# A change to a kernel

A Trainium2 kernel in raw Bass. Each change is traced through the code before it is run; then its result is given, and at the end why.

## The inputs

From the reference program:

~~~python
kernel_name = 'mk_xattn_ffn_d2_seqx_r8_412e62'
~~~

The reference program's inputs, by name, type and shape:

~~~text
x: float32 [8, 128, 256]
ctx_2048: float32 [8, 128, 256]
L0_xattn_encoding: float32 [2, 1, 1, 256, 8]
L0_xattn_Wq: float32 [128, 128]
L0_xattn_bq: float32 [128]
L0_xattn_Wk: float32 [128, 128]
L0_xattn_bk: float32 [128]
L0_xattn_Wv: float32 [128, 128]
L0_xattn_bv: float32 [128]
L0_xattn_Wm: float32 [128, 128]
L0_xattn_bm: float32 [128]
L0_ffn_router_weight: float32 [16, 256]
L0_ffn_e_bias: float32 [16]
L0_ffn_w_up: float32 [16, 256, 128]
L0_ffn_w_down: float32 [16, 128, 256]
L0_ffn_shared_up: float32 [256, 512]
L0_ffn_shared_down: float32 [512, 256]
L1_xattn_Wq: float32 [256, 256]
L1_xattn_Wk: float32 [256, 256]
L1_xattn_Wv: float32 [256, 256]
L1_ffn_W: float32 [256, 256]
L1_ffn_bias: float32 [256]
L1_ffn_rw1: float32 [64, 256]
L1_ffn_rb1: float32 [64]
L1_ffn_rw2: float32 [32, 64]
L1_ffn_rb2: float32 [32]
L1_ffn_A: float32 [16, 16, 256]
L1_ffn_B: float32 [16, 256, 16]
L1_ffn_gates: float32 [16]
~~~

## The kernel

This version passes the check below. Parts that the changes do not touch are left out, as marked.

~~~python
from contextlib import ExitStack
import numpy as np
import concourse.bass as bass
from concourse import mybir
F32 = mybir.dt.float32
BF16 = mybir.dt.bfloat16
I32 = mybir.dt.int32
ALU = mybir.AluOpType
ACT = mybir.ActivationFunctionType
AX_X = mybir.AxisListType.X
P = 128
NB = 8
D = 256
HD = 8
LN_EPS = 1e-5
RMS_EPS = 1e-6
SCALE = HD ** -0.5
TERMS = 6
ROWS = 64
MAX_ROW = 46
VROW = 40
QUADS = 4
SETS = 3
PAIRS = 8
NE = 16
INTER = 128
SHARED = 512
NCH = NE + SHARED // INTER
TOK = NB * P
HALF = TOK // 2
RH = 64
RSQRT_GUESS = 0x5F3759DF
class Steps:
    def __init__(self, eng, sem):
        self.eng, self.sem, self.base, self.n = eng, sem, 0, 0
    def then(self, ins):
        self.n += 1
        ins.then_inc(self.sem, 1)
        self.eng.wait_ge(self.sem, self.base + self.n)
    def enter(self, i, per):
        self.start, self.per, self.base, self.n = self.base + self.n, per, self.base + self.n + i * per, 0
    def leave(self, times):
        assert self.n == self.per, self.n
        self.base, self.n = self.start + times * self.per, 0
def build(nc, t, out):
    with ExitStack() as ctx:
        def sb(name, shape, dt=F32):
            return ctx.enter_context(nc.sbuf_tensor(name, shape, dt))
        def sem(name):
            return ctx.enter_context(nc.semaphore(name))
        psum = ctx.enter_context(nc.psum_tensor("psum", [P, 8, 512], F32))
        xall = sb("xall", [P, NB, D])
# ... lines 53 to 67 left out
        qk_rest = sb("qk_rest", [P, 2, D])
        parts = [sb(f"parts{i}", [P, 2, 3, D], BF16) for i in range(2)]
        qstk = [sb(f"qstk{i}", [P, PAIRS, D], BF16) for i in range(SETS)]
        kstk = [sb(f"kstk{i}", [P, PAIRS, D], BF16) for i in range(SETS)]
        mx = sb("mx", [P, 2, 2, 8])
        mneg = sb("mneg", [P, 2, 2, 8])
        zeros = sb("zeros", [P, 2, 8])
        mpart = sb("mpart", [P, 2, 2, 24], BF16)
        mT = sb("mT", [24, 2, D], BF16)
        prob = [sb(f"prob{i}", [P, 2 * 512]) for i in range(3)]
        fill = prob[2][:].bitcast(BF16)[:, 0:4 * D].rearrange("p (t r n) -> p t r n", t=2, r=2)
        vt = [sb(f"vt{i}", [P, 2, 16, VROW]) for i in range(2)]
        pvT = sb("pvT", [P, 512])
        den = sb("den", [P, 32])
        o2 = sb("o2", [P, 2 * P])
        o3 = sb("o3", [P, 2 * P])
        cb = sb("cb", [P, 1])
        wup = sb("wup", [P, 2, NCH, INTER])
        wdn = sb("wdn", [P, NCH, D])
        wr = sb("wr", [P, 2, NE])
# ... lines 88 to 117 left out
        scr = nc.dram_tensor("stack_scratch", (SETS, 2, P * 8, D), BF16, kind="Internal").ap()
        x_in = [sem(f"x_in{i}") for i in range(2)]
        w_in = sem("w_in")
        rope_in = sem("rope_in")
        eye_in = sem("eye_in")
# ... lines 123 to 126 left out
        misc_free = sem("misc_free")
# ... lines 128 to 133 left out
        v_taken = sem("v_taken")
# ... lines 135 to 169 left out
        dve_step = sem("dve_step")
        pool_step = sem("pool_step")
        def misc(u):
            return psum[:, 4 + (u % 3 if u < A_END else u % 2), :]
        def exp_buf(k):
            return psum[:, 2 * (k % 2):2 * (k % 2) + 2, :]
        def pv_bank(i):
            return psum[:, 6 + i, :]
        MAXES = {0: [[(1, 0), (1, 1)], [(1, 2), (1, 3)], [(1, 4)], [(1, 5)], [(1, 6)], [(1, 7)], [(2, 0)], [(2, 1)]],
                 6: [[(7, k + 2)] if k < 6 else [] for k in range(8)],
                 7: [[]] * 8}
        MAXES.update({b: [[(b + 1, k + 2) if k < 6 else (b + 2, k - 6)] for k in range(8)] for b in range(1, 6)})
        MAXT = {0: {2: (0, 1), 8: (1, 0), 14: (1, 1)}, 7: {}}
        MAXT.update({b: {6: (b + 1, 0), 14: (b + 1, 1)} for b in range(1, 7)})
        def a_uses(b, spot):
            u = [("max", *x) for x in MAXES[b][spot // 2]] if spot % 2 == 0 else []
            u += [("maxT", *MAXT[b][spot])] if spot in MAXT[b] else []
            u += [("q", b + 3)] if b + 3 < NB and spot == 1 else []
            u += [("k", b + 3)] if b + 3 < NB and spot == 5 else []
            u += [("v+wm", b)] if spot == 9 else []
            return u
        def banks_of(use):
            return 2 if use[0] == "max" else 1
        def count(uses, steps, flags, b):
            return sum(len(uses(spot, *flags(b))) for spot in range(2 * steps))
        PROLOGUE = ([("cb", 0), ("k", 0), ("q", 0), ("v", 0), ("k", 1), ("q", 1)]
                    + [("max", 0, n) for n in range(3)] + [("k", 2), ("max", 0, 3), ("q", 2)]
                    + [("max", 0, 4), ("max", 0, 5), ("maxT", 0, 0), ("max", 0, 6), ("max", 0, 7)])
        FIRST = 2
        PRO_AT, N_PRO = {}, 0
        for use_ in PROLOGUE:
            PRO_AT[use_] = N_PRO
            N_PRO += banks_of(use_)
        A_AT, A_END = {}, N_PRO
        for b_ in range(NB):
            for spot_ in range(2 * PAIRS):
                for use_ in a_uses(b_, spot_):
                    A_AT[use_] = A_END
                    A_END += banks_of(use_)
        def first_use(start, uses, steps, flags, b):
            if isinstance(b, int):
                return start + sum(count(uses, steps, flags, x) for x in range(b))
            per = count(uses, steps, flags, 1)
            return start + count(uses, steps, flags, 0) - per + per * b
        CHUNK = NCH // 4
        FFN_IN = 16 * (2 * 4 + 2)
        B_EARLY = 6
        B_USES = ([("xT", b) for b in range(B_EARLY)] + [("wm",), ("lgT", 0)]
                  + [("xT", b) for b in range(B_EARLY, NB)] + [("lgT", 1), ("lg",)])
        BLOCKS = list(range(NE, NCH)) + list(range(NE))
        N_SHARED = NCH - NE
        GROUPS = 1 + NE
        B_END = A_END + len(B_USES)
        C_PRO = [("xT", 0), ("cT", 0), ("qk", 0), ("v", 0), ("qkT", 0), ("xT", 1), ("cT", 1), ("qk", 1), ("xT", 2),
                 ("qkT", 1), ("cT", 2), ("qk", 2)]
        C_AFTER = 4
        C_STEPS = 4
        AHEAD = {"v": 1, "o": -1, "xT": 3, "cT": 3, "qk": 3, "qkT": 2}
        D_EARLY = {(5, 6): ("dxT", 0), (5, 7): ("dxT", 1), (6, 1): ("dxT", 2), (6, 2): ("dxT", 3),
                   (6, 6): ("dh", 0), (7, 3): ("dlg", 0)}
        def c_uses(spot, o, m, t, pqk, late):
            u = [("v",)] if m and spot == 0 else []
            u += [("qkT",)] if t and spot == 3 else []
            u += [("o",)] if o and spot == 4 else []
            u += [("xT",)] if pqk and spot == 5 else []
            u += [("cT",)] if pqk and spot == 5 else []
            u += [("qk",)] if pqk and spot == 7 else []
            u += [D_EARLY[late, spot]] if (late, spot) in D_EARLY else []
            return u
        def c_flags(b):
            return b > 0, b < NB - 1, b < NB - 2, b < NB - 3, b * (b > 4)
        def c_index(flags, use):
            return [x for spot in range(2 * C_STEPS) for x in c_uses(spot, *flags)].index(use)
        C_FIRST = B_END + len(C_PRO)
        def c_base(b):
            return first_use(C_FIRST, c_uses, C_STEPS, c_flags, b)
        C_END = c_base(NB)
        D_USES = [("o",), ("dxT", 4), ("dxT", 5), ("dxT", 6), ("dxT", 7), ("dh", 1), ("dlg", 1)]
        def d_index(use):
            return C_END + D_USES.index(use)
        def y_banks(y):
            return psum[:, 2:4, :] if y % 2 == 0 else psum[:, 6:8, :]
        def stack_rows(par, ten, half):
            return scr[par, ten].rearrange("(k r) n -> r k n", r=P)[:, 4 * half:4 * half + 4, :]
        def parts_count(b):
            return 96 * (b // SETS + 1) + 16 * (b % SETS == 0)
        def ones_of(eng, par):
            halves = vt[par][:].rearrange("m a (g t j) r -> m (a g) t j r", g=2, t=2)
            eng.memset(halves[:, :, 0, :, 24:25], 1.0)
            eng.memset(halves[:, :, 1, :, 17:18], 1.0).then_inc(pv_free, 1)
        def add_factors(eng):
            eng.tensor_tensor(qk[:], rope_ab[:, 0], rope_ab[:, 1], ALU.add).then_inc(qk_ready, 1)
        def take_rest(eng, par):
            eng.tensor_tensor(qk_rest[:], qk[:], parts[par][:, :, 0, :], ALU.subtract).then_inc(rest_done, 1)
        def take_third(eng, par):
            eng.tensor_tensor(parts[par][:, :, 2, :], qk_rest[:], parts[par][:, :, 1, :], ALU.subtract
                              ).then_inc(lo_done, 1)
        block = ctx.enter_context(nc.Block())
        @block.sync
        def _(sp):
            def by_channel(par, ten, first, n):
                return scr[par, ten].rearrange("(c t) n -> c t n", t=8)[:, first:first + n, :]
            x_rows = t["x"].rearrange("b p d -> p b d")
            sp.dma_start(xall[:, 0:FIRST, :], x_rows[:, 0:FIRST, :]).then_inc(x_in[0], 16)
            sp.dma_start(wa[:], t["wa"].rearrange("p (w c) -> p w c", w=6)).then_inc(w_in, 16)
            sp.dma_start(rope[:], t["rope"].rearrange("p (w c) -> p w c", w=2)).then_inc(rope_in, 16)
            sp.dma_start(xall[:, FIRST:NB, :], x_rows[:, FIRST:NB, :]).then_inc(x_in[1], 16)
            sp.dma_start(ctx_all[:, 1, :], t["ctx"][1]).then_inc(ctx_in[1], 16)
            sp.wait_ge(fill_set, 1)
            for ten in range(2):
                for par in range(SETS):
                    sp.dma_start(by_channel(par, ten, TERMS, 2), fill[:, ten]).then_inc(fill_out, 16)
            def write_parts(src, par, done):
                for part, (first, n) in enumerate(((0, 3), (3, 2), (5, 1))):
                    sp.dma_start(by_channel(par, 0, first, n), src[:, 0, part:part + 1, :].broadcast_to((P, n, D))
                                 ).then_inc(done, 16)
                for first, n in ((0, 3), (3, 2), (5, 1)):
                    sp.dma_start(by_channel(par, 1, first, n), src[:, 1, 0:n, :]).then_inc(done, 16)
            def read_stack(par, half, done):
                sp.dma_start(qstk[par][:, 4 * half:4 * half + 4, :], stack_rows(par, 0, half)).then_inc(done, 16)
                sp.dma_start(kstk[par][:, 4 * half:4 * half + 4, :], stack_rows(par, 1, half)).then_inc(done, 16)
# ... lines 291 to 304 left out
            def parts_to_dram(b):
                sp.wait_ge(lo_done, b + 1)
                for half in range(2):
                    if b >= SETS:
                        sp.wait_ge(stack_in[b % SETS][half], 32 * (b // SETS))
                write_parts(parts[b % 2], b % SETS, parts_out[b % SETS])
            def stack_from_dram(b, half):
                sp.wait_ge(parts_out[b % SETS], parts_count(b))
                if b >= SETS:
                    sp.wait_ge(st_full, (b - SETS) * PAIRS + 4 * half + 4)
                read_stack(b % SETS, half, stack_in[b % SETS][half])
            def max_rows(b, half, ready):
                sp.wait_ge(misc_free, ready)
                sp.dma_start(qstk[b % SETS][MAX_ROW:MAX_ROW + 41:8, 4 * half:4 * half + 4, :],
                             mT[:, half, :]).then_inc(mrow_in[half], 16)
            def rows_at(b, half):
                max_rows(b, half, A_AT["maxT", b, half] + 1)
# ... lines 322 to 349 left out
            def parts_c_to_dram(b0, i):
                sp.wait_ge(lo_done, NB + b0 + 2 * i + 1)
                if b0 >= 2:
                    for half in range(2):
                        sp.wait_ge(stack_c[b0 % 2][half], (b0 // 2 + i) * 32)
                write_parts(parts[b0 % 2], b0 % 2, parts_c[b0 % 2])
            def stack_c_from_dram(b0, i, half):
                sp.wait_ge(parts_c[b0 % 2], (b0 // 2 + i) * 96 + 96)
                read_stack(b0 % 2, half, stack_c[b0 % 2][half])
            sp.wait_ge(st_full, NB * PAIRS)
            for b in range(2):
                parts_c_to_dram(b, 0)
                for half in range(2):
                    stack_c_from_dram(b, 0, half)
            def slot_c(b0, i, shape):
                b = b0 + 2 * i
                o, m, t2, pqk, late = c_flags(shape)
                if t2:
                    parts_c_to_dram(b0 + 2, i)
                    sp.wait_ge(st_full, NB * PAIRS + b * C_STEPS + 4)
                    for half in range(2):
                        stack_c_from_dram(b0 + 2, i, half)
# ... lines 372 to 381 left out
        def _(pe):
            def project(b, w, bank):
                src = xn[b % 2][:] if w == 0 else ctx_all[:, b, :]
                for r in range(2):
                    last = nc.tensor.matmul(bank[:, r * D:(r + 1) * D], wa[:, w + r, :], src,
                                            start=True, stop=True)
                last.then_inc(misc_full, 1)
            def values(b, bank):
                for mb in range(2):
                    last = nc.tensor.matmul(bank[:, mb * P:(mb + 1) * P], ctx_all[:, b, mb * P:(mb + 1) * P],
                                            wa[:, 4, :], start=True, stop=True)
                return last
            def max_scores(par, pair, banks):
                for nb in range(2):
                    for s in range(2):
                        rows = slice(ROWS * s, ROWS * s + ROWS)
                        last = nc.tensor.matmul(banks[s][:, nb * D:(nb + 1) * D],
                                                qstk[par][rows, pair, nb * P:(nb + 1) * P], kstk[par][rows, pair, :],
                                                start=True, stop=True)
                last.then_inc(misc_full, 2)
            def max_transpose(half, bank):
                o = bank.bitcast(BF16)
                for nb in range(2):
                    last = nc.tensor.transpose(o[0:24, nb * P:(nb + 1) * P],
                                               mpart[:, half, nb, :], eye16[:])
                last.then_inc(misc_full, 1)
            def scores(b, k, first=False):
                if not first:
                    pe.wait_ge(exp_done, b * PAIRS + k)
                if k % 4 == 0:
                    pe.wait_ge(mrow_in[k // 4], 16 * (b + 1))
                for mb in range(2):
                    for s in range(2):
                        rows = slice(ROWS * s, ROWS * s + ROWS)
                        last = nc.tensor.matmul(exp_buf(k)[:, s, mb * D:(mb + 1) * D],
                                                kstk[b % SETS][rows, k, mb * P:(mb + 1) * P],
                                                qstk[b % SETS][rows, k, :], start=True, stop=True)
                last.then_inc(st_full, 1)
            def pv(b, t):
                pe.wait_ge(exp_done, b * PAIRS + 2 * t + 3)
                if t == 0:
                    pe.wait_ge(pv_free, b + 2)
                    pe.wait_ge(v_taken, b)
                g, low = t // 2, t % 2 == 0
                for mb in range(2):
                    for j in range(4):
                        k, s = 2 * t + j // 2, j % 2
                        last = nc.tensor.matmul(
                            pv_bank(1)[32 * j:32 * j + 32, g * D:(g + 1) * D],
                            vt[b % 2][:, mb, 4 * t + j, 8:40] if low else vt[b % 2][:, mb, 4 * t + j, 0:32],
                            prob[(b * PAIRS + k) % 3][:, (2 * s + mb) * D:(2 * s + mb + 1) * D],
                            start=(low and mb == 0), stop=(not low and mb == 1), skip_group_check=True)
                last.then_inc(pv_done, 1)
            def output(bank):
                return nc.tensor.matmul(bank, wa[:, 5, :], o3[:], start=True, stop=True)
            pe.wait_ge(w_in, 32)
            nc.tensor.matmul(misc(0)[:, 0:1], wa[:, 5, :], cols[:, 4:5], start=True, stop=True).then_inc(misc_full, 1)
            pe.wait_ge(eye_in, 32)
            for use in PROLOGUE[1:]:
                kind, b = use[0:2]
                u = PRO_AT[use]
                if u + banks_of(use) > 3:
                    pe.wait_ge(misc_free, u - 3 + banks_of(use))
                if kind == "q":
                    pe.wait_ge(xn_ready, b + 1)
                    project(b, 0, misc(u))
                elif kind == "k":
                    pe.wait_ge(ctx_in[b], 16)
                    project(b, 2, misc(u))
                elif kind == "v":
                    values(0, misc(u)).then_inc(misc_full, 1)
                elif kind == "maxT":
                    pe.wait_ge(neg_done, 1)
                    max_transpose(0, misc(u))
                else:
                    if use[2] % 4 == 0:
                        pe.wait_ge(stack_in[0][use[2] // 4], 32)
                    max_scores(0, use[2], (misc(u), misc(u + 1)))
            scores(0, 0, first=True)
            def a_use(use, bank, u):
                kind, b = use[0:2]
                pe.wait_ge(misc_free, u - 3 + banks_of(use))
                if kind == "max":
                    if use[2] % 4 == 0:
                        pe.wait_ge(stack_in[b % SETS][use[2] // 4], 32 * (b // SETS + 1))
                    max_scores(b % SETS, use[2], (bank, misc(u + 1)))
                elif kind == "q":
                    pe.wait_ge(xn_ready, b + 1)
                    project(b, 0, bank)
                elif kind == "k":
                    pe.wait_ge(ctx_rest, 16)
                    project(b, 2, bank)
                elif kind == "maxT":
                    pe.wait_ge(neg_done, 2 * b + use[2] + 1)
                    max_transpose(use[2], bank)
                else:
                    if b + 1 < NB:
                        last = values(b + 1, bank[:, 0:D])
                    if b:
                        pe.wait_ge(o3_ready, b)
                        last = output(bank[:, D:2 * D])
                    last.then_inc(misc_full, 1)
            for b in range(NB):
                for spot in range(2 * PAIRS):
                    step = spot // 2
                    if spot % 4 == 3:
                        pv(b, step // 2)
                    elif spot % 2:
                        pass
                    elif step < PAIRS - 1:
                        scores(b, step + 1)
                    elif b + 1 < NB:
                        scores(b + 1, 0)
                    for use in a_uses(b, spot):
                        a_use(use, misc(A_AT[use]), A_AT[use])
            def transposes(blocks, bank):
                for n, blk in enumerate(blocks):
                    last = nc.tensor.transpose(bank[:, n * P:(n + 1) * P], blk, eye[:])
                last.then_inc(misc_full, 1)
            def up(c, g):
                n = c * NCH + g
                if n >= 2:
                    pe.wait_ge(relu_done, n - 1)
                elif n == 0:
                    pe.wait_ge(misc_free, A_END + 4)
                for f in range(2):
                    last = nc.tensor.matmul(psum[:, n % 2, :], wup[:, f, BLOCKS[g], :],
                                            xnT[:, f, c * HALF:(c + 1) * HALF], start=(f == 0), stop=(f == 1))
                last.then_inc(h_full, 1)
            def down(c, g):
                n = c * NCH + g
                first, final = g == 0 or g >= N_SHARED, g >= N_SHARED - 1
                y = c * GROUPS + max(0, g - N_SHARED + 1)
                pe.wait_ge(a_done, n + 1)
                if first and y >= 2:
                    pe.wait_ge(y_free, y - 1)
                for j in range(4):
                    last = nc.tensor.matmul(y_banks(y)[:, j // 2, (j % 2) * D:(j % 2 + 1) * D],
                                            act2[n % 2][:, j * P:(j + 1) * P], wdn[:, BLOCKS[g], :],
                                            start=(first and j % 2 == 0), stop=final, skip_group_check=True)
                if final:
                    last.then_inc(y_full, 1)
# ... lines 524 to 576 left out
            def c_use(kind, b, par, bank, u):
# ... lines 578 to 596 left out
                else:
                    pe.wait_ge(o3_ready, NB + b + 1)
                    transposes([o3[:, f * P:(f + 1) * P] for f in range(2)], bank)
            def scores_c(b, par, k, first=False):
                if not first:
                    pe.wait_ge(exp_done, NB * PAIRS + b * C_STEPS + k)
                for pp in range(2):
                    for ch in range(2):
                        for s in range(2):
                            at, rows = 2 * pp + ch, slice(ROWS * s, ROWS * s + ROWS)
                            last = nc.tensor.matmul(exp_buf(k)[:, s, at * P:(at + 1) * P],
                                                    kstk[par][rows, 2 * k + pp, ch * P:(ch + 1) * P],
                                                    qstk[par][rows, 2 * k + pp, ch * P:(ch + 1) * P],
                                                    start=True, stop=True)
                last.then_inc(st_full, 1)
            def pv_c(b, par, k):
                pe.wait_ge(exp_done, NB * PAIRS + b * C_STEPS + k + 2)
                if k % 2 == 0:
                    pe.wait_ge(pv_free, NB + 2 * b + k // 2 + 1)
# ... lines 616 to 670 left out
            def ring(use):
                u = d_index(use)
                if use[0] == "o":
                    pe.wait_ge(misc_free, u - 1)
                    c_use("o", NB - 1, 1, misc(u), u)
                else:
                    pe.wait_ge(misc_free, u - 1 if use[0] == "dxT" else u)
                    d_use(*use, misc(u))
            def wide(b):
                if b >= 4:
                    pe.wait_ge(result, b - 3)
                for f in range(2):
                    last = nc.tensor.matmul(psum[:, b % 4, :], xnT[:, f, b * P:(b + 1) * P], wd[:, f, :],
                                            start=(f == 0), stop=(f == 1))
                last.then_inc(wide_done, 1)
            def flip_wxa(b):
                if b >= 2:
                    pe.wait_ge(wt_done, b - 1)
                pe.wait_ge(wxa_done, b + 1)
                for f in range(2):
                    last = nc.tensor.transpose(psum[:, 6 + b % 2, f * P:(f + 1) * P], wxa[b % 4][:, f * P:(f + 1) * P],
                                               eye[:])
                last.then_inc(wt_full, 1)
            def delta(b):
                pe.wait_ge(wt_done, b + 1)
                for f in range(2):
                    last = nc.tensor.matmul(psum[:, b % 4, 0:D], wxaT[b % 2][:, f, :], wb[:, f, :],
                                            start=False, stop=(f == 1), skip_group_check=True)
                last.then_inc(delta_done, 1)
            pe.wait_ge(exp_done, NB * (PAIRS + C_STEPS) + 1)
            pe.wait_ge(misc_free, C_END)
            wide(0)
# ... lines 703 to 725 left out
            flip_wxa(4)
            for b in range(4, NB):
                if b + 1 < NB:
                    flip_wxa(b + 1)
                delta(b)
        @block.scalar
        def _(act):
            def exps(b, k):
                act.wait_ge(st_full, b * PAIRS + k + 1)
                nc.scalar.activation(prob[(b * PAIRS + k) % 3][:], exp_buf(k).rearrange("p a n -> p (a n)"), ACT.Exp,
                                     scale=SCALE).then_inc(exp_done, 1)
            def first_parts(b):
                act.wait_ge(qk_ready, b + 2)
                if b >= 2:
                    act.wait_ge(parts_out[(b - 2) % SETS], parts_count(b - 2))
                nc.scalar.copy(parts[b % 2][:, :, 0, :], qk[:]).then_inc(hi_done, 1)
            def second_parts(b):
                act.wait_ge(rest_done, b + 1)
                nc.scalar.copy(parts[b % 2][:, :, 1, :], qk_rest[:]).then_inc(mid_done, 1)
            def take_values(b):
                u = A_AT["v+wm", b - 1]
                act.wait_ge(misc_full, u + 1)
                if b >= 2:
                    act.wait_ge(pv_done, QUADS * (b - 1))
                nc.scalar.copy(vt[b % 2][:, :, :, 8:16], misc(u)[:, 0:D].rearrange("m (a h d) -> m a h d", a=2, d=HD)
                               ).then_inc(v_taken, 1)
            act.dma_start(cols[:], t["cols"]).then_inc(w_in, 16)
            act.dma_start(ctx_all[:, 0, :], t["ctx"][0]).then_inc(ctx_in[0], 16)
            act.dma_start(eye[:], t["eye"]).then_inc(eye_in, 16)
            act.dma_start(eye16[:], t["eye16"]).then_inc(eye_in, 16)
            act.dma_start(ctx_all[:, 2, :], t["ctx"][2]).then_inc(ctx_in[2], 16)
            act.drain().then_inc(exp_done, 1)
            def inner_weights(first):
                e = slice(first, first + CHUNK)
                act.dma_start(wup[:, :, e, :], t["wup"][:, :, e, :]).then_inc(ffn_in, 16)
                act.dma_start(wdn[:, e, :], t["wdn"][:, e, :]).then_inc(ffn_in, 16)
# ... lines 762 to 782 left out
            def activate(c, g):
                n = c * NCH + g
                act.wait_ge(h_full, n + 1)
                nc.scalar.activation(rel[n % 2][:], psum[:, n % 2, :], ACT.Relu).then_inc(relu_done, 1)
                act.wait_ge(relu_done, n + 1)
                nc.scalar.activation(act2[n % 2][:], rel[n % 2][:], ACT.Square).then_inc(a_done, 1)
# ... lines 789 to 792 left out
            nc.scalar.activation(sc[:].rearrange("p b e -> p (b e)"), misc(u)[:, 0:NB * NE],
                                 ACT.Exp, scale=-1.0).then_inc(sig_ready, 1)
            for g in range(3, NCH):
                activate(0, g)
            def squares(b, u, bank):
                act.wait_ge(misc_full, u + 1)
                nc.scalar.activation(sq[:], bank, ACT.Square).then_inc(sq_done, 1)
            def first_parts_c(u, bank, par, gone):
                act.wait_ge(misc_full, u + 1)
                if gone is not None:
                    act.wait_ge(parts_c[par], gone * 96)
                nc.scalar.copy(parts[par][:, :, 0, :], bank.rearrange("p (t n) -> p t n", t=2)).then_inc(hi_done, 1)
            def second_parts_c(u, par):
                act.wait_ge(misc_free, u + 1)
                nc.scalar.copy(parts[par][:, :, 1, :], qk_rest[:]).then_inc(mid_done, 1)
# ... lines 808 to 820 left out
            def silu_exp(c, u):
                act.wait_ge(misc_full, u + 1)
                nc.scalar.activation(eh[:], misc(u)[:, 0:D], ACT.Exp, bias=nrb1[:, 1:2], scale=-1.0
                                     ).then_inc(eh_done, 1)
            def gap_exp(c):
                act.wait_ge(gap_done, c + 1)
                nc.scalar.activation(top_i[:, 0:4], top_i[:, 0:4], ACT.Exp).then_inc(egap_done, 1)
            def slot_c(b0, i, shape):
                b = b0 + 2 * i
                o, m, t2, pqk, late = flags = c_flags(shape)
                for k in range(C_STEPS):
                    act.wait_ge(st_full, NB * PAIRS + b * C_STEPS + k + 1)
                    nc.scalar.activation(prob[k % 2][:], exp_buf(k).rearrange("p a n -> p (a n)"), ACT.Exp,
                                         scale=SCALE).then_inc(exp_done, 1)
# ... lines 835 to 851 left out
            def take_wxa(b):
                act.wait_ge(wt_full, b + 1)
                if b >= 2:
                    act.wait_ge(delta_done, b - 1)
                nc.scalar.copy(wxaT[b % 2][:], psum[:, 6 + b % 2, 0:D].rearrange("p (f n) -> p f n", f=2)
                               ).then_inc(wt_done, 1)
# ... lines 858 to 865 left out
        def _(pool):
            steps = Steps(pool, pool_step)
            def rotate(ready):
                pool.wait_ge(misc_free, ready)
                add_factors(nc.gpsimd)
            def rest(b, par):
                pool.wait_ge(hi_done, b + 1)
                take_rest(nc.gpsimd, par)
            def third(b, par):
                pool.wait_ge(mid_done, b + 1)
                take_third(nc.gpsimd, par)
            def negate(ready, half):
                pool.wait_ge(misc_free, ready)
                part = [mpart[:, half].rearrange("n b (s q p) -> n b s q p", s=2, q=3)[:, :, :, q, :] for q in range(3)]
                m, x, zero = (v.rearrange("n b (s p) -> n b s p", s=2) for v in (mneg[:, half], mx[:, half], zeros[:]))
                steps.then(nc.gpsimd.tensor_tensor(m, zero, x, ALU.subtract))
                for q in range(2):
                    steps.then(nc.gpsimd.tensor_tensor(part[q], m, zero, ALU.add))
                    steps.then(nc.gpsimd.tensor_tensor(m, m, part[q], ALU.subtract))
                nc.gpsimd.tensor_tensor(part[2], m, zero, ALU.add).then_inc(neg_done, 1)
# ... lines 886 to 890 left out
            def normalize(b):
                nc.gpsimd.tensor_scalar(xn[b % 2][:], xall[:, b, :], nmean[:, b:b + 1], rstd[:, b:b + 1],
                                        ALU.add, ALU.mult).then_inc(xn_ready, 1)
            def divide(b):
                pool.wait_ge(den_ready, b + 1)
                if b:
                    pool.wait_ge(o3_ready, b)
                cells = pvT[:].rearrange("p (g n r) -> p g n r", g=2, r=32)
                o = o2[:].rearrange("p (n g t d) -> p g n t d", g=2, t=2, d=HD)
                by = den[:].rearrange("p (g n t) -> p g n t", g=2, t=2)
                for g in range(2):
                    last = nc.gpsimd.tensor_tensor(
                        o[:, g], cells[:, g, :, 0:2 * HD].rearrange("p n (t d) -> p n t d", d=HD),
                        by[:, g].unsqueeze(3).broadcast_to((P, 8, 2, HD)), ALU.mult)
                last.then_inc(o2_ready, 1)
            def negate_at(b, half):
                negate(A_AT["max", b, 4 * half + 3] + 2, half)
            rotate(PRO_AT["q", 1] + 1)
            rest(1, 1)
            third(1, 1)
            pool.wait_ge(stats_ready, 1)
            normalize(3)
            rotate(PRO_AT["q", 2] + 1)
            rest(2, 0)
            negate(PRO_AT["max", 0, 3] + 2, 0)
            third(2, 0)
            negate(PRO_AT["max", 0, 7] + 2, 1)
            for b in range(NB):
                if b:
                    divide(b - 1)
                if b + 1 < NB:
                    negate_at(b + 1, 0)
                if b + 3 < NB:
                    rotate(A_AT["k", b + 3] + 1)
                    rest(b + 3, (b + 3) % 2)
                    if b + 4 < NB:
                        pool.wait_ge(misc_free, PRO_AT["q", 2] + 1 if b == 0 else A_AT["q", b + 2] + 1)
                        normalize(b + 4)
                    third(b + 3, (b + 3) % 2)
# ... lines 930 to 936 left out
        def _(dve):
# ... lines 938 to 944 left out
                                                   ALU.mult, ALU.add))
                for _ in range(3):
                    steps.then(nc.vector.tensor_tensor(a, o, v, ALU.mult))
                    steps.then(nc.vector.scalar_tensor_tensor(out=a, in0=a, scalar=-0.5, in1=o,
                                                              op0=ALU.mult, op1=ALU.mult))
                    steps.then(nc.vector.scalar_tensor_tensor(out=o, in0=a, scalar=1.5, in1=o,
                                                              op0=ALU.add, op1=ALU.mult))
            def rows_of(b):
                return xall[:, b, :] if isinstance(b, int) else xall[:, bass.ds(b, 1), :].rearrange("p o n -> p (o n)")
            def norm_stats(first, n):
                for b in range(first, first + n):
                    last = nc.vector.bn_stats(stats[:, b, :], xall[:, b, :])
                steps.then(last)
                for b in range(first, first + n):
                    last = nc.vector.bn_aggr(mv[:, b, :], stats[:, b, :])
                steps.then(last)
                rsqrt(rstd[:, first:first + n], mv[:, first:first + n, 1], 1.0, LN_EPS, n)
            def normalize(b, par):
                nc.vector.tensor_scalar(xn[par][:], xall[:, b, :], mv[:, b, 0:1], rstd[:, b:b + 1] if isinstance(b, int)
                                        else rstd[:, bass.ds(b, 1)], ALU.subtract, ALU.mult).then_inc(xn_ready, 1)
            def factors(ten, bank):
                for r in range(2):
                    last = nc.vector.scalar_tensor_tensor(
                        out=rope_ab[:, r, ten, :], in0=bank[:, r * D:(r + 1) * D],
                        scalar=cols[:, 2 * ten + r:2 * ten + r + 1], in1=rope[:, r, :], op0=ALU.add, op1=ALU.mult)
                last.then_inc(misc_free, 1)
            def take_values(par, bank):
                return nc.vector.tensor_copy(vt[par][:, :, :, 8:16],
                                             bank[:, 0:D].rearrange("m (a h d) -> m a h d", a=2, d=HD))
            def row_max(pair, s, bank):
                half, p4 = pair // 4, pair % 4
                nc.vector.tensor_reduce(mx[:, half, :, 4 * s + p4:4 * s + p4 + 1],
                                        bank.rearrange("n (b m) -> n b m", b=2), AX_X, ALU.max).then_inc(misc_free, 1)
            def take_maxT(half, bank):
                nc.vector.tensor_copy(mT[:, half, :], bank.bitcast(BF16)[0:24, 0:D]).then_inc(misc_free, 1)
            def add_output(b, bank):
                xb = rows_of(b)
                return nc.vector.scalar_tensor_tensor(out=xb, in0=bank[:, D:2 * D], scalar=cb[:], in1=xb,
                                                      op0=ALU.add, op1=ALU.add)
            def flip(b):
                dve.wait_ge(pv_done, b * QUADS + QUADS)
                nc.vector.transpose(pvT[:], pv_bank(1)).then_inc(pv_free, 1)
                dve.wait_ge(pv_free, b + 3)
                nc.vector.reciprocal(den[:].rearrange("p (x t) -> p x t", t=2),
                                     pvT[:].rearrange("p (x r) -> p x r", r=32)[:, :, 2 * HD:2 * HD + 2]
                                     ).then_inc(den_ready, 1)
            def flip_back(b):
                dve.wait_ge(o2_ready, b + 1)
                nc.vector.transpose(o3[:], o2[:]).then_inc(o3_ready, 1)
            steps.then(nc.vector.memset(vt[0][:], 0.0))
            ones_of(nc.vector, 0)
            dve.wait_ge(x_in[0], 16)
            norm_stats(0, FIRST)
            for b in range(FIRST):
# ... lines 999 to 1001 left out
            nc.vector.memset(fill[:, 1, 1], 0.0)
            nc.vector.tensor_copy(fill[:, 1, 0], cols[:, 7:8].broadcast_to((P, D))).then_inc(fill_set, 1)
            dve.wait_ge(rope_in, 16)
            steps.then(nc.vector.tensor_scalar(rope[:, 1, :], rope[:, 1, :], cols[:, 6:7], None, ALU.mult))
            for use in PROLOGUE:
                kind, b = use[0:2]
                u = PRO_AT[use]
                dve.wait_ge(misc_full, u + banks_of(use))
                if kind == "cb":
                    nc.vector.tensor_scalar(cb[:], misc(u)[:, 0:1], cols[:, 5:6], None, ALU.add).then_inc(misc_free, 1)
                elif kind == "v":
                    take_values(0, misc(u)).then_inc(misc_free, 1)
                elif kind == "max":
                    for s in range(2):
                        row_max(use[2], s, misc(u + s))
                elif kind == "maxT":
                    take_maxT(0, misc(u))
                else:
                    if b and kind == "k":
                        dve.wait_ge(qk_ready, b + 1)
                    factors(int(kind == "k"), misc(u))
                    if (kind, b) == ("q", 0):
                        dve.wait_ge(misc_free, u + 1)
                        dve.wait_ge(qk_ready, 1)
                        add_factors(nc.vector)
                        dve.wait_ge(hi_done, 1)
                        take_rest(nc.vector, 0)
                        dve.wait_ge(mid_done, 1)
                        take_third(nc.vector, 0)
                    if (kind, b) == ("q", 1):
                        dve.wait_ge(x_in[1], 16)
                        norm_stats(FIRST, NB - FIRST)
                        normalize(2, 0)
                        nc.vector.tensor_scalar(nmean[:], mv[:, :, 0], -1.0, None, ALU.mult).then_inc(stats_ready, 1)
            def a_use(use, bank, u):
                kind, b = use[0:2]
                dve.wait_ge(misc_full, u + banks_of(use))
                if kind == "max":
                    if use[2] % 4 == 0:
                        dve.wait_ge(neg_done, 2 * (b - 1) + use[2] // 4 + 1)
                    for s in range(2):
                        row_max(use[2], s, misc(u + s))
                elif kind == "q":
                    dve.wait_ge(qk_ready, b + 1)
                    factors(0, bank)
                elif kind == "k":
                    factors(1, bank)
                elif kind == "maxT":
                    if b:
                        dve.wait_ge(mrow_in[use[2]], 16 * b)
                    take_maxT(use[2], bank)
                else:
                    if b + 1 < NB:
                        dve.wait_ge(v_taken, b + 1)
                    if b:
                        add_output(b - 1, bank).then_inc(misc_free, 1)
                    else:
                        nc.vector.drain().then_inc(misc_free, 1)
            for b in range(NB):
                for spot in range(2 * PAIRS):
                    if spot == 1 and b:
                        flip(b - 1)
                    if spot == 6 and b:
                        flip_back(b - 1)
                    for use in a_uses(b, spot):
                        a_use(use, misc(A_AT[use]), A_AT[use])
                    if spot == 2 and b == NB - 1:
                        norm_stats(0, B_EARLY)
                        for early in range(2):
                            normalize(early, early)
            flip(NB - 1)
            flip_back(NB - 1)
            for i in range(2):
                nc.vector.memset(vt[i][:, :, :, 16:17], 1.0)
            def spread(small, big, n):
                return small.unsqueeze(2).broadcast_to((P, big, n))
            def pick(hot_o, peak, v, groups, n):
                num = rows[:, 3 * NE:3 * NE + n] if n == NE else rows[:, 4 * NE - n:4 * NE]
                num = num.unsqueeze(1).broadcast_to((P, groups, n))
                th = hot_t[:].rearrange("p b e -> p (b e)")[:, 0:groups * n].rearrange("p (b e) -> p b e", e=n)
                low = top_i[:, 0:groups]
                steps.then(nc.vector.tensor_reduce(peak.unsqueeze(2), v, AX_X, ALU.max))
                steps.then(nc.vector.tensor_tensor(th, v, spread(peak, groups, n), ALU.is_equal))
                steps.then(nc.vector.tensor_tensor(th, th, num, ALU.mult))
                steps.then(nc.vector.tensor_reduce(low.unsqueeze(2), th, AX_X, ALU.min))
                steps.then(nc.vector.tensor_tensor(hot_o, num, spread(low, groups, n), ALU.is_equal))
            def drop(v, hot_i):
                steps.then(nc.vector.scalar_tensor_tensor(out=v, in0=hot_i, scalar=-3.0e38, in1=v,
                                                          op0=ALU.mult, op1=ALU.add))
# ... lines 1091 to 1195 left out
            def divide_c(b, i):
                dve.wait_ge(pv_done, NB * QUADS + b * C_STEPS + 2 * (i + 1))
                nc.vector.transpose(pvT[:], pv_bank(i)).then_inc(pv_free, 1)
                dve.wait_ge(pv_free, NB + 2 * b + i + 3)
                cells = pvT[:].rearrange("p (x r) -> p x r", r=32)
                steps.then(nc.vector.reciprocal(den[:, 0:16], cells[:, :, HD]))
                steps.then(nc.vector.tensor_tensor(
                    o2[:, i * P:(i + 1) * P].rearrange("p (n g d) -> p g n d", n=4, d=HD),
                    cells[:, :, 0:HD].rearrange("p (g n) d -> p g n d", g=4),
                    den[:, 0:16].rearrange("p (g n) -> p g n", g=4).unsqueeze(3).broadcast_to((P, 4, 4, HD)), ALU.mult))
                if i == 1:
                    nc.vector.transpose(o3[:], o2[:]).then_inc(o3_ready, 1)
# ... lines 1208 to 1260 left out
            def slot_c(b0, i, shape):
# ... lines 1262 to 1266 left out
                for spot in range(2 * C_STEPS):
                    if spot in (3, 7):
                        divide_c(b, spot // 7)
                    for kind, *what in c_uses(spot, *flags):
# ... lines 1271 to 1275 left out
                        if kind == "v" and shape:
                            dve.wait_ge(pv_done, NB * QUADS + b * C_STEPS)
                        c_use(kind, (b0 + AHEAD[kind]) % 2, misc(c_base(b0) + n), b + AHEAD[kind])
                        n += 1
# ... lines 1280 to 1293 left out
            def ring(use):
                u = d_index(use)
                dve.wait_ge(misc_full, u + 1)
                if use[0] == "o":
                    c_use("o", 1, misc(u), NB - 1)
                else:
                    d_use(*use, misc(u))
            def weigh(b):
                dve.wait_ge(wide_done, b + 1)
                if b >= 4:
                    dve.wait_ge(wt_full, b - 3)
                nc.vector.tensor_tensor(wxa[b % 4][:].rearrange("p (e r) -> p e r", e=NE),
                                        psum[:, b % 4, D:2 * D].rearrange("p (e r) -> p e r", e=NE),
                                        spread(comb[:, b, :], NE, D // NE), ALU.mult).then_inc(wxa_done, 1)
            def add_bias(b):
                steps.then(nc.vector.tensor_tensor(xall[:, b, :], xall[:, b, :], rows[:, 4 * NE:4 * NE + D], ALU.add))
            def finish(b):
                dve.wait_ge(delta_done, b + 1)
                nc.vector.tensor_tensor(xall[:, b, :], psum[:, b % 4, 0:D], xall[:, b, :], ALU.add
                                        ).then_inc(result, 1)
# ... lines 1314 to 1340 left out
def layouts(inp):
# ... lines 1342 to 1351 left out
    wq, wk, wv, wm = (a[f"L0_xattn_W{x}"] for x in "qkvm")
# ... lines 1353 to 1360 left out
    def blocks(w):
        return w.reshape(2, P, -1).transpose(1, 0, 2)
# ... lines 1363 to 1381 left out
    t = {"wr": blocks(a["L0_ffn_router_weight"].T), "rows": np.broadcast_to(row, (P, row.size)),
         "wup": np.concatenate([up, s_up], axis=2), "wdn": np.concatenate([dn, s_dn], axis=1),
         "wc": wc, "wd": blocks(np.concatenate([a["L1_ffn_W"].T, wA], axis=1)), "wb": blocks(wB),
         "w1": blocks(a["L1_ffn_rw1"].T), "w2": rw2, "rb1": np.tile(a["L1_ffn_rb1"], 2).reshape(2 * RH, 1),
# ... lines 1386 to 1388 left out
def kernel(**inputs):
    import concourse.bacc as bacc
    from concourse.bass_utils import run_bass_kernel_spmd
    nc = bacc.Bacc("TRN2", target_bir_lowering=False, num_devices=1)
    arrays = {f"in_{k}": v for k, v in layouts(inputs).items()}
    t = {k[3:]: nc.dram_tensor(k, v.shape, mybir.dt.from_np(v.dtype), kind="ExternalInput").ap()
         for k, v in arrays.items()}
    out = nc.dram_tensor("out_0", (NB, P, D), F32, kind="ExternalOutput").ap()
    build(nc, t, out)
    return run_bass_kernel_spmd(nc, [arrays], core_ids=[0]).results[0]["out_0"]
~~~

## The check

Each version is built for the chip and then run in the instruction-level simulator with its race detector on. The run must end, and the outputs must be finite and agree with the reference within bounds. A version can fail by a data race, a semaphore race, a deadlock, NaN or inf, wrong values, a read of memory that it has not written, or a refusal by the build. The simulator fills memory that was never written with NaN and refuses most reads of bytes that still belong to an earlier tile. The race detector takes semaphore waits and drains, with what follows from them, as order. Queue order serves between TensorE's matmuls and transposes, except in the row-tile case below; on another engine it does not order a compute instruction's write after an earlier compute instruction's read, whatever the distance. It also counts as data races, when nothing orders them, two engines on one PSUM bank and 32-partition quadrant, reads included; two matmuls from different row tiles of one tiling mode into one bank and quadrant; and two Pool instructions in which different Q7 cores both read or both write the same 16 partitions, the cores being counted from each operand's start partition. A wait on an engine's compute instruction covers its earlier compute instructions. Most reads of SBUF or PSUM bytes last written under another tensor's name are refused, padding included.

## Change 1, to the kernel above

~~~diff
--- before.py
+++ after.py
@@ -74,8 +74,8 @@
         zeros = sb("zeros", [P, 2, 8])
         mpart = sb("mpart", [P, 2, 2, 24], BF16)
         mT = sb("mT", [24, 2, D], BF16)
-        prob = [sb(f"prob{i}", [P, 2 * 512]) for i in range(3)]
-        fill = prob[2][:].bitcast(BF16)[:, 0:4 * D].rearrange("p (t r n) -> p t r n", t=2, r=2)
+        prob = [sb(f"prob{i}", [P, 2 * 512]) for i in range(4)]
+        fill = prob[3][:].bitcast(BF16)[:, 0:4 * D].rearrange("p (t r n) -> p t r n", t=2, r=2)
         vt = [sb(f"vt{i}", [P, 2, 16, VROW]) for i in range(2)]
         pvT = sb("pvT", [P, 512])
         den = sb("den", [P, 32])
@@ -184,17 +184,17 @@
         def a_uses(b, spot):
             u = [("max", *x) for x in MAXES[b][spot // 2]] if spot % 2 == 0 else []
             u += [("maxT", *MAXT[b][spot])] if spot in MAXT[b] else []
-            u += [("q", b + 3)] if b + 3 < NB and spot == 1 else []
-            u += [("k", b + 3)] if b + 3 < NB and spot == 5 else []
-            u += [("v+wm", b)] if spot == 9 else []
+            u += [("q", b + 3)] if b + 3 < NB and spot == 3 else []
+            u += [("k", b + 3)] if b + 3 < NB and spot == 7 else []
+            u += [("v+wm", b)] if spot == 11 else []
             return u
         def banks_of(use):
             return 2 if use[0] == "max" else 1
         def count(uses, steps, flags, b):
             return sum(len(uses(spot, *flags(b))) for spot in range(2 * steps))
         PROLOGUE = ([("cb", 0), ("k", 0), ("q", 0), ("v", 0), ("k", 1), ("q", 1)]
-                    + [("max", 0, n) for n in range(3)] + [("k", 2), ("max", 0, 3), ("q", 2)]
-                    + [("max", 0, 4), ("max", 0, 5), ("maxT", 0, 0), ("max", 0, 6), ("max", 0, 7)])
+                    + [("max", 0, n) for n in range(4)] + [("k", 2), ("max", 0, 4), ("q", 2)]
+                    + [("max", 0, 5), ("maxT", 0, 0), ("max", 0, 6), ("max", 0, 7)])
         FIRST = 2
         PRO_AT, N_PRO = {}, 0
         for use_ in PROLOGUE:
@@ -429,14 +429,13 @@
                         last = nc.tensor.matmul(
                             pv_bank(1)[32 * j:32 * j + 32, g * D:(g + 1) * D],
                             vt[b % 2][:, mb, 4 * t + j, 8:40] if low else vt[b % 2][:, mb, 4 * t + j, 0:32],
-                            prob[(b * PAIRS + k) % 3][:, (2 * s + mb) * D:(2 * s + mb + 1) * D],
+                            prob[k % 4][:, (2 * s + mb) * D:(2 * s + mb + 1) * D],
                             start=(low and mb == 0), stop=(not low and mb == 1), skip_group_check=True)
                 last.then_inc(pv_done, 1)
             def output(bank):
                 return nc.tensor.matmul(bank, wa[:, 5, :], o3[:], start=True, stop=True)
             pe.wait_ge(w_in, 32)
             nc.tensor.matmul(misc(0)[:, 0:1], wa[:, 5, :], cols[:, 4:5], start=True, stop=True).then_inc(misc_full, 1)
-            pe.wait_ge(eye_in, 32)
             for use in PROLOGUE[1:]:
                 kind, b = use[0:2]
                 u = PRO_AT[use]
@@ -451,6 +450,7 @@
                 elif kind == "v":
                     values(0, misc(u)).then_inc(misc_full, 1)
                 elif kind == "maxT":
+                    pe.wait_ge(eye_in, 32)
                     pe.wait_ge(neg_done, 1)
                     max_transpose(0, misc(u))
                 else:
@@ -484,8 +484,10 @@
             for b in range(NB):
                 for spot in range(2 * PAIRS):
                     step = spot // 2
-                    if spot % 4 == 3:
-                        pv(b, step // 2)
+                    if spot == 1 and b:
+                        pv(b - 1, QUADS - 1)
+                    elif spot % 4 == 1 and spot > 1:
+                        pv(b, spot // 4 - 1)
                     elif spot % 2:
                         pass
                     elif step < PAIRS - 1:
@@ -494,6 +496,7 @@
                         scores(b + 1, 0)
                     for use in a_uses(b, spot):
                         a_use(use, misc(A_AT[use]), A_AT[use])
+            pv(NB - 1, QUADS - 1)
             def transposes(blocks, bank):
                 for n, blk in enumerate(blocks):
                     last = nc.tensor.transpose(bank[:, n * P:(n + 1) * P], blk, eye[:])
@@ -732,7 +735,7 @@
         def _(act):
             def exps(b, k):
                 act.wait_ge(st_full, b * PAIRS + k + 1)
-                nc.scalar.activation(prob[(b * PAIRS + k) % 3][:], exp_buf(k).rearrange("p a n -> p (a n)"), ACT.Exp,
+                nc.scalar.activation(prob[k % 4][:], exp_buf(k).rearrange("p a n -> p (a n)"), ACT.Exp,
                                      scale=SCALE).then_inc(exp_done, 1)
             def first_parts(b):
                 act.wait_ge(qk_ready, b + 2)
@@ -910,9 +913,9 @@
             third(1, 1)
             pool.wait_ge(stats_ready, 1)
             normalize(3)
+            negate(PRO_AT["max", 0, 3] + 2, 0)
             rotate(PRO_AT["q", 2] + 1)
             rest(2, 0)
-            negate(PRO_AT["max", 0, 3] + 2, 0)
             third(2, 0)
             negate(PRO_AT["max", 0, 7] + 2, 1)
             for b in range(NB):
@@ -951,10 +954,12 @@
                                                               op0=ALU.add, op1=ALU.mult))
             def rows_of(b):
                 return xall[:, b, :] if isinstance(b, int) else xall[:, bass.ds(b, 1), :].rearrange("p o n -> p (o n)")
-            def norm_stats(first, n):
+            def bn_stats_of(first, n):
                 for b in range(first, first + n):
                     last = nc.vector.bn_stats(stats[:, b, :], xall[:, b, :])
-                steps.then(last)
+                return last
+            def norm_stats(first, n, given=0):
+                steps.then(bn_stats_of(first + given, n - given))
                 for b in range(first, first + n):
                     last = nc.vector.bn_aggr(mv[:, b, :], stats[:, b, :])
                 steps.then(last)
@@ -1024,13 +1029,15 @@
                         dve.wait_ge(misc_free, u + 1)
                         dve.wait_ge(qk_ready, 1)
                         add_factors(nc.vector)
+                        dve.wait_ge(x_in[1], 16)
+                        bn_stats_of(FIRST, 2)
                         dve.wait_ge(hi_done, 1)
                         take_rest(nc.vector, 0)
+                        bn_stats_of(FIRST + 2, 2)
                         dve.wait_ge(mid_done, 1)
                         take_third(nc.vector, 0)
                     if (kind, b) == ("q", 1):
-                        dve.wait_ge(x_in[1], 16)
-                        norm_stats(FIRST, NB - FIRST)
+                        norm_stats(FIRST, NB - FIRST, 4)
                         normalize(2, 0)
                         nc.vector.tensor_scalar(nmean[:], mv[:, :, 0], -1.0, None, ALU.mult).then_inc(stats_ready, 1)
             def a_use(use, bank, u):
@@ -1059,13 +1066,13 @@
                         nc.vector.drain().then_inc(misc_free, 1)
             for b in range(NB):
                 for spot in range(2 * PAIRS):
-                    if spot == 1 and b:
+                    if spot == 3 and b:
                         flip(b - 1)
-                    if spot == 6 and b:
+                    if spot == 8 and b:
                         flip_back(b - 1)
                     for use in a_uses(b, spot):
                         a_use(use, misc(A_AT[use]), A_AT[use])
-                    if spot == 2 and b == NB - 1:
+                    if spot == 3 and b == NB - 1:
                         norm_stats(0, B_EARLY)
                         for early in range(2):
                             normalize(early, early)
~~~

### Trace

1. Hunks, in order.
 - `prob` grows from 3 to 4 buffers of [P, 1024] fp32 (+4096 B per partition), and `fill` becomes a view of `prob[3]`.
 - `a_uses`: q moves from spot 1 to 3, k from 5 to 7, v+wm from 9 to 11. This changes `A_AT`, hence misc banks 4-6.
 - `PROLOGUE`: max 3 goes before k 2, max 4 before q 2.
 - `pv` reads `prob[k % 4]`.
 - The `eye_in` wait moves to the maxT branch.
 - PE: pv(b, t) moves to spot 4t+5, with t=3 at spot 1 of the next block and the last one after the loop.
 - `exps` writes `prob[k % 4]`.
 - Pool: negate(max 0,3) goes before rotate(q 2).
 - DVE: `norm_stats` is split, and four `bn_stats` and the `x_in[1]` wait move into the (q,0) branch.
 - DVE: flip moves from spot 1 to 3, flip_back from 6 to 8, and the early norm from spot 2 to 3.

2. Is `prob[k % 4]` overwritten while pv still reads it? `exps(b, k)` waits `st_full >= 8b+k+1`, the increment of scores(b, k), and a wait on a PE instruction covers earlier PE instructions. Exp (b,4) overwrites what pv(b,0) reads: pv(b,0) is at spot 5, scores(b,4) at spot 6. Exp (b,6) overwrites pv(b,1)'s input: spot 9 against spot 10. Exp (b+1,0) overwrites pv(b,2)'s: spot 13 against spot 14. Exp (b+1,1) has scores at spot 0 of b+1, also later. Exp (b+1,2) overwrites pv(b,3)'s: spot 1 against scores at spot 2. Each reader precedes the awaited scores.

3. Spot arithmetic: `spot // 4 - 1` gives 0, 1, 2 at spots 5, 9, 13. Spot 1 with b>0 gives pv(b-1,3), and `pv(NB - 1, QUADS - 1)` follows the loop, so all 32 are issued in order. pv(b,t) waits `exp_done >= 8b+2t+3`. With the initial drain increment, that means exps 0..2t+1 of block b. At t=3 this is 8b+9, all eight. Nothing later is required, so spot 1 of block b+1 waits on no exp of that block.

4. Does flip deadlock with pv? flip(b-1) on DVE at spot 3 waits `pv_done >= 4b`, produced at PE spot 1. Before that PE needs `misc_free` for the spot-0 max, which DVE supplies ahead of flip. pv(b,0) at PE spot 5 waits `pv_free >= b+2`. Flip itself waits `pv_free >= b+3` for its own argument, so after flip(b-1) the count is b+2. DVE reaches flip with no need of PE spot 5. The last flip(7) waits 32, after PE's extra pv. Bank 7 is written by pv and read by flip only, and pv(b,0) is held until the read ends.

5. PSUM accumulation order: t=0 starts columns of g=0, t=1 stops them, t=2 starts g=1. The Trainium skill (PSUM) says a `first_mm` clears the bits of the whole bank in its quadrants, not the data. As g=0 has finished before t=2, nothing is lost.

6. Pool: `divide(b-1)` waits `den_ready >= b`, from DVE spot 3. Next `negate_at(b+1,0)` waits max(b+1,3), at spot 2. PE maxT(b+1,0) at spot 6 then waits that negate. DVE max(b+1,4) at spot 4 waits `neg_done >= 2b+2`, the previous iteration's last negate, so there is no circle. flip_back at spot 8 waits `o2_ready >= b`, from divide. PE's v+wm at spot 11 waits `o3_ready >= b`, from spot 8. Closed for a middle block.

7. Block 0: max (1,0) waits `neg_done >= 1` and (1,4) waits 2, both from Pool's prologue. maxT(0,1) at spot 2 waits 2. Pool's negate(0,1) follows third(2,0), which depends on ACT and `rotate(PRO_AT["q", 2] + 1)`, reached by prologue work.

8. Prologue indices: cb 0, k0 1, q0 2, v 3, k1 4, q1 5, max0 6, max1 8, max2 10, max3 12, k2 14, max4 15, q2 17, max5 18, maxT 20, max6 21, max7 23, end 25. A max at u uses banks u and u+1 and waits `misc_free >= u-1`, which frees users u-3 and u-2. DVE's k2 waits `qk_ready >= 3`, Pool's rotate for block 1, which precedes the moved negate. That negate waits `misc_free >= 14`, supplied by DVE before k2. The factors stay ordered: k2 before q2, and rotate waits q2.

9. Block order of q and k: q(b+3) at spot 3 waits `qk_ready >= b+4`, so `rope_ab` has been consumed. k at spot 7 follows it, and rotate waits on k, which covers q. Pool's xn overwrite waits for `A_AT["q", b+2]`, recomputed from the new order.

10. Is the removed early `eye_in` wait needed? Project, values and max read `wa`, xn, `ctx_all`, qstk and kstk, none of them eye. `max_transpose` reads `eye16`, after the moved wait for both DMAs. Later `transposes` come after it.

11. `fill`: DVE writes it and SP's DMAs read it, still under a prob name. The overwriting exp is now (0,3) where it was (0,2). An order that ACT held from the DMA reads before exp (0,2) still holds for the later (0,3), since the scores waits only grow. The waits on `fill_out` are in omitted lines, but nothing moves earlier.

12. Statistics: `bn_stats_of(2,2)` comes after `x_in[1] >= 16`, a DMA queued without waits. `bn_stats_of(4,2)` and, in `norm_stats(2, 6, 4)`, rows 6-7 follow. `steps.then` waits on the last, which covers the earlier four, so every stats row 2..7 is ordered before `bn_aggr`. Bytes of `qk`, `qk_rest` and `parts` are disjoint from these.

13. Early norm at spot 3 of block 7 reads xall rows 0..5; row 5 was written by add_output(5) at block 6 spot 11. Is that same-engine write ordered? The Trainium skill (Vector engine) says DRAIN alone does not make such a read safe. flip(6), now at spot 3 just before, waits on its own `pv_free` increment, which covers the write. xn's last PE reads, q 6 and q 7, are blocks earlier.

14. After the loop: `A_END` is unchanged, as the uses are the same. DVE's B work follows flip(7), and up(0) waits `misc_free >= A_END + 4`, so the later bank-6/7 writes come after the pv read. In C, `prob[0]` and `prob[1]` were last read by pv(7,2), behind the awaited scores.

15. ACT's interleaving of exps, `first_parts` and `take_values` is left out (762 to 782). v+wm at spot 11 now needs exps 0..4, where spot 9 needed 0..3. k at spot 7 needs exps 0..2, where it needed 0..1. A `take_values(b+1)` placed exactly before exp 4, or a `first_parts` placed exactly before exp 2, would circle. The printed lines do not show where they sit. On the other side, the use after v+wm is now max(b+2,0) at spot 12, with scores(b,7) issued first, so a late placement is safe.

16. Space grows by 4 KiB; the total cannot be formed because many declarations are hidden.

17. Weighing: no printed line gives a race or a cycle. The riskiest access is exp (b+1,2) over `prob[2]`, closed by `st_full` from scores at spot 2, after pv(b,3) at spot 1. The remaining doubt is ACT's hidden order. The forecast is that the version passes.

Verdict before the run: it passes the check (chance of passing: 80 in 100).

### Result

The version passed the check. It also gave the right result on a Trainium2 chip.

## Why change 1 passed

A near version failed with a data race:

~~~text
RaceCondition: Single-core race (core 0)
READ(xall) without proper synchronization with prior op WRITE(xall) which is DVE instruction #255, but this READ is only synchronized with DVE instructions through #254.
Prior Instruction I-4166 : DVE TensorScalarPtr wait:S[v_taken]>=7 out=[dt.float32@xall_set+1280:[[2048, 128], [1, 256]]] in=[dt.float32@psum_set+3328:[[4096, 128], [1, 256]], dt.float32@cb_set:[[1, 128], [1, 1]], dt.float32@xall_set+1280:[[2048, 128], [1, 256]]] op0=AluOpType.add reverse0=False op1=AluOpType.add reverse1=False apply_transpose=False is_tensor_scalar_addr=False is_scalar_tensor_tensor=True is_tensor_tensor_scan=False negate_second_output=False  update:S[misc_free]++1
[cut]
~~~

From that version to this one:

~~~diff
--- before.py
+++ after.py
@@ -1073,5 +1073,5 @@
                     for use in a_uses(b, spot):
                         a_use(use, misc(A_AT[use]), A_AT[use])
-                    if spot == 2 and b == NB - 1:
+                    if spot == 3 and b == NB - 1:
                         norm_stats(0, B_EARLY)
                         for early in range(2):
~~~

The most fragile place is the early `norm_stats(0, B_EARLY)` in block 7. Its `bn_stats` reads xall blocks 0..5, and block 5 is written by `add_output(5)` in block 6. That write carries only `.then_inc(misc_free, 1)`, and DVE does not wait on it there.

What orders the read is `flip(6)`. Its transpose increments `pv_free`, and `dve.wait_ge(pv_free, b + 3)` makes DVE wait on that later DVE instruction. By the check's rule a wait on an engine's compute instruction covers its earlier compute instructions.

The change moves `flip(b - 1)` from spot 1 to spot 3. With the norm left at spot 2, it runs before `flip(6)`. The near version shows this: the message names a DVE write at `xall_set+1280` (element 5 × 256, block 5) under `S[v_taken]>=7`, which is the v+wm use of block 6, and says the read is synchronized only through #254, one short of #255. Its sole differing line is `spot == 2`. At `spot == 3` the flip comes first in the same iteration.

The deciding rule comes from the check and the message. The Vector engine page agrees that the DRAIN alone does not make a same-engine read after write safe; what the near version would do on a chip is not run.

The trace in hindsight. Step 13 decided it: it names the `add_output(5)` write and the `flip(6)` wait that orders the read after it, which is the near version's fault. Step 17 nevertheless ranks exp (b+1,2) over `prob[2]` as the riskiest access. That pair is ordered by `st_full`, but it is not where the neighbour broke.

Step 15's doubt about the ACT placement rested on left-out lines, as did step 11's `fill_out` waits; the pass settles both for the simulator, and step 16's unformed space total for the build. Step 14 recounts correctly: `prob[0]` and `prob[1]` are last read by pv(7,2), with k = 4 and 5.

To carry over. When a wait-bearing call such as `flip` moves later in a DVE stream, list the same-engine reads that leaned on its wait for an earlier write, and check that each still comes after it.
